# A change to a kernel

A Trainium2 kernel in raw Bass. Each change is traced through the code before it is run; then its result is given, and at the end why.

## The inputs

The reference program's inputs, by name, type and shape:

~~~text
L0_attn_x: float32 [8, 1024, 128]
L0_attn_W: float32 [128, 384]
L0_attn_b: float32 [384]
L0_ffn_wqkv: float32 [2, 128, 1536]
L0_ffn_q_scale: float32 [2, 64]
L0_ffn_k_scale: float32 [2, 64]
L0_ffn_wo: float32 [2, 512, 128]
L0_ffn_ln_g: float32 [2, 128]
L0_ffn_ln_b: float32 [2, 128]
L0_ffn_w1: float32 [2, 128, 682]
L0_ffn_b1: float32 [2, 682]
L0_ffn_w2: float32 [2, 341, 128]
L0_ffn_b2: float32 [2, 128]
~~~

## The kernel

This version passes the check below. Parts that the changes do not touch are left out, as marked.

~~~python
import concourse.bass as bass
from concourse import mybir
from contextlib import ExitStack
P = 128
BATCH = 8
SEQ = 1024
DIM = 128
TPB = SEQ // P
TILES = BATCH * TPB
DEPTH = 2
HEADS = 8
DH = 64
INNER = HEADS * DH
WINDOW = 64
HALF = DH // 2
HID = int(DIM * 4 * 2 / 3)
# ... lines 17 to 19 left out
GT = 4
GROUPS = TILES // GT
BANK = 512
SLOTS = TILES + 2
LN_EPS = 1e-5
NORM_MIN2 = 1e-24
ATT_SCALE = float(DIM) ** -0.5
QK_SCALE = 8.0
NEG = -3.0e38
BAND_NEG = -1.0e26
WA_LOADS, WF_LOADS = 6, 12
DMA = 16
REGION = 14848
def build_program(nc, x, W, b, wqkv, q_scale, k_scale, wo, ln_g, ln_b, w1, b1, w2, b2, xpos, out):
# ... lines 34 to 36 left out
    mm, tr = nc.tensor.matmul, nc.tensor.transpose
    with ExitStack() as ctx:
# ... lines 39 to 42 left out
        xs = sb("xs", [P, TILES, DIM])
        ys = sb("ys", [P, BATCH * (TPB + 1), DIM])
        ident = sb("ident", [P, P])
        identb = sb("identb", [P, P], bf16)
        causal = sb("causal", [P, P], bf16)
        band = sb("band", [P, 3, BANK], bf16)
# ... lines 49 to 52 left out
        w_in = sb("w_in", [P, 3 * DIM])
        b_col = sb("b_col", [P, 2])
# ... lines 55 to 69 left out
        st = sb("st", [P, TPB, 6])
        mv = sb("mv", [P, TPB, 2])
        rstd = sb("rstd", [P, TPB])
        xn = part(TPB, DIM)
        xT = part(SEQ)
# ... lines 75 to 78 left out
        pT = part(SEQ)
        o_sb = part(TPB, DIM)
# ... lines 81 to 86 left out
        rstd3 = sb("rstd3", [P, 2, 3])
        nmean3 = sb("nmean3", [P, 2, 3])
# ... lines 89 to 91 left out
        w_o = sb("w_o", [P, INNER // P, DIM])
        base = sb("base", [P, TPB, 4, DH])
        tab = sb("tab", [P, TPB, 4, DH])
        qks = sb("qks", [P, 4, DH])
        w_qkv_hi = sb("w_qkv_hi", [P, 3 * INNER], f32r)
        w_qkv_lo = sb("w_qkv_lo", [P, 3 * INNER], f32r)
        hT_hi = sb("hT_hi", [P, 2, P], f32r)
        hT_lo = sb("hT_lo", [P, 2, P], f32r)
        part(2 * DIM)
# ... lines 101 to 104 left out
        wqT = part(2, HEADS // 2, P)
        wkT = part(HEADS // 2, 2 * P)
        part(BANK)
# ... lines 108 to 111 left out
        oT = part(HEADS // 2, P)
        ss = sb("ss", [P, 2, 2 * HEADS])
        sums = sb("sums", [P, 2 * HEADS, 2])
        rr = sb("rr", [P, 2 * HEADS])
        q_nrm = part(INNER)
        h_in = part(2, DIM)
        wnegmax = sb("wnegmax", [P, HEADS])
        wrowsum = sb("wrowsum", [P, 2, HEADS])
        hc = part(2, GT, DIM)
        used[0] = 2 * DIM + 2 * INNER + 4 * INNER + 2 * INNER
# ... lines 122 to 124 left out
        w_2 = sb("w_2", [P, NB, DIM])
        w_1_hi = sb("w_1_hi", [P, 2 * HID], f32r)
        w_1_lo = sb("w_1_lo", [P, 2 * HID], f32r)
# ... lines 128 to 131 left out
        used[0] = 6 * SEQ
# ... lines 133 to 138 left out
        st2 = sb("st2", [P, GT, 6])
        mv2 = sb("mv2", [P, GT, 2])
        rstd2 = sb("rstd2", [P, 2, GT])
        nmr2 = sb("nmr2", [P, 2, GT])
        PS = ctx.enter_context(nc.psum_tensor("PS", [P, 8 * BANK], f32))
# ... lines 144 to 150 stand in the diff
            vs_lo1 o_ps ot_ok wo_ps q_turned k_turned hc_ld0 hc_ld1 c_step c_mv c_part c_rs c_hn c_t_ps c_hT c_hi c_lo
            c_g_ps c_gel c_hid c_out_ps c_out_free f_step f_mv f_part f_rs f_app f_add f_end stored a_y a_rinv updated ones""".split()
        S = {n: sem(n) for n in names}
        def h_loaded(l, t, u):
            return S[f"h_ld{u}"], 4 * DMA * (l * (TILES // 2) + (t >> 1) + 1)
        def hi_shifted(l, t, u):
            return S[f"vs_hi{u}"], DMA * (l * (TILES // 2) + (t >> 1) + 1)
        def lo_shifted(l, t, u):
            return S[f"vs_lo{u}"], DMA * (l * (TILES // 2 - u) + (t >> 1) + 1)
        def group_loaded(l, g, u):
            return S[f"hc_ld{u}"], 4 * DMA * (l * (GROUPS // 2) + (g >> 1) + 1)
        def group_rows(g):
            return ys[:, (g >> 1) * (TPB + 1) + 1 + (g & 1) * GT:(g >> 1) * (TPB + 1) + 1 + (g & 1) * GT + GT, :]
# ... lines 164 to 167 left out
        def hidden(gu, m):
            return hid_tail[:, gu] if m == NB - 1 else hid[:, gu * (NB - 1) + m]
        def bounded(v, low, high):
            return v.with_bounds(min_val=low, max_val=high)
        def yslot(t):
# ... lines 173 to 183 stand in the diff
            sp.dma_start(bv_all[:], b[2 * DIM:3 * DIM].partition_broadcast(P)).then_inc(S["w_in_ld"], DMA)
            def load(done, pairs):
                for dst, src in pairs:
                    sp.dma_start(dst, src, allow_slow_non_contiguous=True).then_inc(S[done], DMA)
            def load_attention_weights(l):
                at = bass.ds(l, 1)
                loads = [(w_qkv[:], wqkv[at].rearrange("a c n -> (a c) n")),
                         (w_o[:], wo[at].rearrange("a (k c) n -> (a c) k n", c=P))]
                for s, scale in enumerate((q_scale, k_scale)):
                    loads.append((qks[:, s, :], scale[at].rearrange("a c -> (a c)").partition_broadcast(P)))
                    loads.append((qks[:, 2 + s, :], scale[at].rearrange("a c -> (a c)").partition_broadcast(P)))
                assert len(loads) == WA_LOADS
                load("wa_ld", loads)
            def load_ff_weights(l):
# ... lines 198 to 201 left out
                         (w_2[TAIL:TAIL + 1, 2, :], b2[at]),
                         (ln_cols[:, 0:1], ln_g[at].rearrange("a c -> c a")),
                         (ln_cols[:, 1:2], ln_b[at].rearrange("a c -> c a"))]
                for s in range(2):
                    for m, (o, n) in enumerate(HBLK):
# ... lines 207 to 218 stand in the diff
                    sp.dma_start(base[:, :, s, h:h + HALF], xpos[:, :, s, HALF - h:DH - h]).then_inc(S["consts"], DMA)
            load_ff_weights(0)
            def shifted(l, t, u, free=None):
                s = yslot(t)
                if free is not None:
                    sp.wait_ge(S["xt_ps"], free)
                sp.dma_start(h_in[:, u, 0:DIM // 2], ys[:, bass.ds(s, 1), 0:DIM // 2]).then_inc(S[f"h_ld{u}"], DMA)
                sp.dma_start(h_in[P // 8:P, u, DIM // 2:], ys[P // 8 - 1:P - 1, bass.ds(s, 1), DIM // 2:]).then_inc(S[f"h_ld{u}"], DMA)
                sp.dma_start(h_in[1:P // 8, u, DIM // 2:], ys[0:P // 8 - 1, bass.ds(s, 1), DIM // 2:]).then_inc(S[f"h_ld{u}"], DMA)
                sp.dma_start(h_in[0:1, u, DIM // 2:], ys[P - 1:P, bass.ds(s - 1, 1), DIM // 2:]).then_inc(S[f"h_ld{u}"], DMA)
            def values_own(l, t):
                k, u = t % 4, t % 2
                sp.wait_ge(S["v_ok"], l * TILES + t + 1)
                sp.dma_start(wvs[u * WINDOW:(u + 1) * WINDOW, u, :], wv[0:WINDOW, k, :]).then_inc(S[f"vs_hi{u}"], DMA)
            def values_on(l, t):
                k, u = t % 4, t % 2
                sp.wait_ge(S["v_ok"], l * TILES + t + 1)
                if t:
                    sp.wait_ge(S["o_ps"], l * TILES + t)
                sp.dma_start(wvs[u * WINDOW:(u + 1) * WINDOW, 1 - u, :], wv[WINDOW:P, k, :]).then_inc(S[f"vs_lo{u}"], DMA)
            def shifted_group(l, bt, gu):
                s = bt * (TPB + 1) + 1 + gu * GT
                sp.dma_start(hc[:, gu, :, 0:DIM // 2], ys[:, bass.ds(s, GT), 0:DIM // 2]).then_inc(S[f"hc_ld{gu}"], DMA)
                sp.dma_start(hc[P // 8:P, gu, :, DIM // 2:], ys[P // 8 - 1:P - 1, bass.ds(s, GT), DIM // 2:]).then_inc(S[f"hc_ld{gu}"], DMA)
                sp.dma_start(hc[1:P // 8, gu, :, DIM // 2:], ys[0:P // 8 - 1, bass.ds(s, GT), DIM // 2:]).then_inc(S[f"hc_ld{gu}"], DMA)
                sp.dma_start(hc[0:1, gu, :, DIM // 2:], ys[P - 1:P, bass.ds(s - 1, GT), DIM // 2:]).then_inc(S[f"hc_ld{gu}"], DMA)
            for l in range(0, DEPTH):
                sp.wait_ge(S["h_go"], l + 1)
# ... lines 247 to 253 left out
                for t in range(TILES):
# ... lines 255 to 258 left out
                    if t == 40:
                        sp.wait_ge(S["updated"], l * TILES + 4 * GT)
                        shifted_group(l, 0, 0)
                        shifted_group(l, 0, 1)
                    if l and t == 2:
                        sp.wait_ge(S["stream"], 2 * l + 1)
                        load_ff_weights(l)
                def groups_of(bt):
                    for gu in range(2):
                        sp.wait_ge(S["c_t_ps"], l * GROUPS + 2 * bt + gu - 1)
                        shifted_group(l, bt, gu)
                        if l == DEPTH - 1 and 2 * bt + gu >= 8:
                            store(2 * bt + gu - 8)
                def store(g):
                    if g < GROUPS - 2:
                        sp.wait_ge(S["f_add"], g + 1)
                    else:
                        sp.wait_ge(S["f_end"], g - (GROUPS - 2) + 1)
                    sp.dma_start(out_t[g >> 1][:, (g & 1) * GT:(g & 1) * GT + GT, :], group_rows(g)).then_inc(S["stored"], DMA)
                for bt in range(1, BATCH):
                    groups_of(bt)
                    if bt == 1 and l + 1 < DEPTH:
                        sp.wait_ge(S["wo_ps"], (l + 1) * TILES)
                        load_attention_weights(l + 1)
            for g in range(GROUPS - 8, GROUPS):
                store(g)
            sp.wait_ge(S["stored"], DMA * GROUPS)
        @block.gpsimd
# ... lines 287 to 336 stand in the diff
                pool.tensor_tensor(r, mv3[:, u, :, 1], eps[:, 0:3], ALU.add).then_inc(S["pool_step"], 1)
                pool.tensor_tensor(m, mv3[:, u, :, 0], neg_one[:, 0:3], ALU.mult).then_inc(S["pool_step"], 1)
                pool.wait_ge(S["pool_step"], step + 2)
                pool.tensor_tensor(r, r, half_neg[:, 0:3], ALU.pow).then_inc(S["pool_step"], 1)
                pool.wait_ge(S["pool_step"], step + 3)
                pool.tensor_tensor(m, m, r, ALU.mult).then_inc(S["ln_rs"], 1)
            for s in range(4):
                slot_norms(s, s % 2, s - 2 if s > 2 else None)
# ... lines 345 to 350 stand in the diff
                    halves = lambda a: a.rearrange("p (h two d) -> p h two d", two=2, d=HALF)
                    return pool.tensor_tensor(halves(rsum[:, s * INNER:(s + 1) * INNER]), halves(terms[:, s, 0, :]),
                                              halves(terms[:, s, 1, :])[:, :, ::-1, :], ALU.add)
                def q_added(t):
# ... lines 355 to 371 left out
                def k_normed(t):
# ... lines 373 to 377 left out
                    pool.tensor_tensor(k_rot.rearrange("p (h d) -> p h d", d=DH), rsum[:, INNER:].rearrange("p (h d) -> p h d", d=DH),
                                       rr[:, HEADS:].unsqueeze(2).broadcast_to([P, HEADS, DH]), ALU.mult).then_inc(S["k_ok"], 1)
                for t in range(TILES + 1):
# ... lines 381 to 386 left out
                    if l == 0 and t == 0:
                        slot_norms(SLOTS - 1, 1, SLOTS - 3)
                def final_rstd(g):
# ... lines 390 to 394 left out
                    pool.tensor_tensor(m, mv2[:, :, 0], neg_one[:, 0:GT], ALU.mult).then_inc(S["f_part"], 1)
# ... lines 396 to 398 left out
                    pool.tensor_tensor(m, m, r, ALU.mult).then_inc(S["f_rs"], 1)
                def final_add(g):
                    pool.wait_ge(S["f_app"], g + 1)
                    pool.tensor_tensor(group_rows(g), group_rows(g), xs[:, g * GT:(g + 1) * GT, :], ALU.add).then_inc(S["f_add"], 1)
                def group_rstd(g):
# ... lines 404 to 408 left out
                    pool.tensor_tensor(fnm[:], fmv[:, :, 0], neg_one[:, 0:GT], ALU.mult).then_inc(S["c_part"], 1)
# ... lines 410 to 412 left out
                    pool.tensor_tensor(fnm[:], fnm[:], frs[:], ALU.mult).then_inc(S["c_rs"], 1)
# ... lines 414 to 418 left out
                        final_rstd(g - 4)
            for g in range(GROUPS - 4, GROUPS):
                final_rstd(g)
                final_add(g - 2)
# ... lines 423 to 435 stand in the diff
                else:
                    done = A(kT[:, u, c], bank(ps), ACT.Identity, bias=b_col[:, 1:2])
                done.then_inc(S["ch_a"], 1)
            def first_exps(g, i):
                n, u = (i + 1) * P, i % 2
                act.wait_ge(S["a_nm"], g + 1)
                A(prob[:, u, 0:n], PS[:, u * 2 * BANK:u * 2 * BANK + n], ACT.Exp,
                  bias=negmax[:, u:u + 1], accum_out=rowsum[:, u:u + 1]).then_inc(S["a_exp"], 1)
            def o_apply(t, i, slot):
                u = (i + 1) % 2
                act.wait_ge(S["ln_rs"], slot)
                A(o_sb[:, i % TPB, :], o_sb[:, i % TPB, :], ACT.Identity, bias=nmean3[:, u, O:O + 1],
                  scale=rstd3[:, u, O:O + 1]).then_inc(S["a_oap"], 1)
            def first_h():
                act.wait_ge(S["xt_ps"], 1)
                A(hT_hi[:, 0, :], bank(7, P), ACT.Copy).then_inc(S["h_hi"], 1)
            def first_attention(bt, u, first=False, last=False):
                for i in range(TPB):
                    g = bt * TPB + i
                    act.wait_ge(S["a_pt"], g + 1)
                    n = min((i + 1) * P, BANK)
# ... lines 457 to 466 stand in the diff
                    act.wait_ge(S["a_pv"], g + 1)
                    A(o_sb[:, i, :], bank(6, DIM), ACT.Copy, scale=rinv[:, i % 2:i % 2 + 1]).then_inc(S["a_o"], 1)
            for j in range(6):
                piece_out(0, 0, j, j)
            first_exps(0, 0)
            first_attention(0, 0, first=True)
            first_attention(1, 1)
            for p in range(1, BATCH // 2 - 1):
                first_attention(2 * p, 0)
                first_attention(2 * p + 1, 1)
            first_attention(BATCH - 2, 0)
            first_attention(BATCH - 1, 1, last=True)
            o_apply(TILES - 2, TPB - 2, TILES)
            for l in range(0, DEPTH):
                def h_evac(t):
# ... lines 482 to 484 left out
                    A(hT_hi[:, t % 2, :], bank(6, P), ACT.Copy).then_inc(S["h_hi"], 1)
                def square(t, s):
# ... lines 487 to 490 left out
                    A(sq[:, s * INNER:(s + 1) * INNER], bank(s), ACT.Square).then_inc(S["k_sq" if s else "q_sq"], 1)
                def v_evac(t, k):
# ... lines 493 to 498 left out
                    A(wv[:, k, :], bank(2), ACT.Copy).then_inc(S["v_ok"], 1)
                def exps(t, r):
                    G, u = l * TILES + t, t % 2
                    act.wait_ge(S["mx_ok"], 2 * G + r + 1)
                    for g in range(HEADS // 2):
                        h = 2 * g + r
                        last = A(wprob[:, r, g, :], bank(3 + r, P, g * P), ACT.Exp, bias=wnegmax[:, h:h + 1],
                                 accum_out=wrowsum[:, u, 4 * r + g:4 * r + g + 1])
                    last.then_inc(S["probs"], 1)
                def q_evac(t):
                    act.wait_ge(S["q_turned"], l * TILES + t + 1)
                    A(wqT[:, t % 2], bank(5).rearrange("p (g c) -> p g c", c=P), ACT.Copy).then_inc(S["q_t"], 1)
                def k_evac(t):
                    u = t % 2
                    act.wait_ge(S["k_turned"], l * TILES + t + 1)
                    A(wkT[:, :, u * P:(u + 1) * P], bank(6).rearrange("p (g c) -> p g c", c=P), ACT.Copy).then_inc(S["k_t"], 1)
                def pt_evac(t, r):
                    act.wait_ge(S["pt_ps"], 2 * (l * TILES + t) + r + 1)
                    A(wpT[:, r].rearrange("p g c -> p (g c)"), bank(turned[r]), ACT.Copy).then_inc(S["pt_ok"], 1)
                def ot_evac(t):
                    act.wait_ge(S["o_ps"], l * TILES + t + 1)
                    A(oT, bank(7), ACT.Copy).then_inc(S["ot_ok"], 1)
                def here(t):
                    return 0 <= t < TILES
                def slot(t):
                    if t == TILES:
                        act.wait_ge(S["wf_ld"], DMA * WF_LOADS * (l + 1))
# ... lines 526 to 548 left out
                def hT_evac(g):
                    act.wait_ge(S["c_t_ps"], l * GROUPS + g + 1)
                    A(hcT, bank(2 if g else 0), ACT.Identity, bias=ln_cols[:, 1:2], scale=ln_cols[:, 0:1]).then_inc(S["c_hT"], 1)
                    act.wait_ge(S["c_hT"], l * GROUPS + g + 1)
                    A(hcT_hi[:], hcT, ACT.Copy).then_inc(S["c_hi"], 1)
                def gelus(g, blocks):
                    for m in blocks:
                        o, n = HBLK[m]
                        act.wait_ge(S["c_g_ps"], NB * (l * GROUPS + g) + m + 1)
                        A(gel[0:n, m, :], bank(up_banks(g, m)[1])[0:n], ACT.Gelu, bias=b_1[0:n, 1, m:m + 1]).then_inc(S["c_gel"], 1)
                def final_apply(g, tiles=range(GT)):
                    act.wait_ge(S["f_rs"], g + 1)
                    rows = group_rows(g)
                    for i in tiles:
                        last = A(rows[:, i, :], rows[:, i, :], ACT.Identity, bias=nmr2[:, g & 1, i:i + 1], scale=rstd2[:, g & 1, i:i + 1])
                    if i == GT - 1:
                        last.then_inc(S["f_app"], 1)
                def group_norm(g):
                    act.wait_ge(S["c_rs"], l * GROUPS + g + 1)
                    for i in range(GT):
                        last = A(hc[:, g & 1, i, :], hc[:, g & 1, i, :], ACT.Identity, bias=fnm[:, i:i + 1], scale=frs[:, i:i + 1])
# ... lines 570 to 579 left out
                def next_h():
                    act.wait_ge(S["xt_ps"], (l + 1) * TILES + 1)
                    A(hT_hi[:, 0, :], bank(0, P), ACT.Copy).then_inc(S["h_hi"], 1)
                def next_square(s):
                    act.wait_ge(S["ss_sum"], (l + 1) * TILES)
                    act.wait_ge(S["k_ps" if s else "q_ps"], (l + 1) * TILES + 1)
                    A(sq[:, s * INNER:(s + 1) * INNER], bank(s), ACT.Square).then_inc(S["k_sq" if s else "q_sq"], 1)
# ... lines 587 to 609 left out
        def _(dve):
# ... lines 611 to 614 left out
            def stats(dst_mv, dst_st, tiles, n, base_count, s="c_step", k=0):
                for i in range(n):
                    last = V.bn_stats(dst_st[:, i, :], tiles(i))
                last.then_inc(S[s], 1)
                wait_then_go(S[s], base_count + 1, k)
                for i in range(n):
# ... lines 621 to 650 stand in the diff
            def weights_part(i, l=0):
                c = slice((i % 3) * INNER, (i % 3 + 1) * INNER)
                if i < 3:
                    V.tensor_copy(w_qkv_hi[:, c], w_qkv[:, c]).then_inc(S["w_part"], 1)
                else:
                    dve.wait_ge(S["w_part"], 6 * l + i - 2)
                    V.tensor_tensor(w_qkv_lo[:, c], w_qkv[:, c], w_qkv_hi[:, c].bitcast(f32), ALU.subtract).then_inc(S["w_part"], 1)
            def first_low():
# ... lines 659 to 666 stand in the diff
                                PS[:, (i % 2) * 2 * BANK:(i % 2) * 2 * BANK + (i + 1) * P], AX.X, ALU.max,
                                negate=True).then_inc(S["a_nm"], 1)
            def x1_sum(bt, i, t):
                dve.wait_ge(S["a_oap"], t + 1)
                V.tensor_tensor(xt_(bt, i), xt_(bt, i), o_sb[:, i, :], ALU.add).then_inc(S["x1_step"], 1)
            def slot_stats(u, o=None, n=None, y=None):
# ... lines 673 to 679 left out
                if y is not None:
                    t, bt, i = y
                    wait_then_go(S["x1_step"], t + 1, 1)
                    last = V.bn_stats(st3[:, u, Y, :], xt_(bt, i))
                if last is not None:
                    last.then_inc(S["ln_step"], 1)
            def slot_aggr(s, u, which, count):
                wait_then_go(S["ln_step"], count)
                for k in which:
                    last = V.bn_aggr(mv3[:, u, k, :], st3[:, u, k, :])
                last.then_inc(S["ln_mv"], 1)
            def slot_apply(dst, src, u, k):
                return V.tensor_scalar(dst, src, mv3[:, u, k, 0:1], rstd3[:, u, k:k + 1], ALU.subtract, ALU.mult)
            def first_attention(bt, u, first=False, more=True, last=False):
                if more:
                    dve.wait_ge(S["x_ld"], DMA * (bt + 3))
                for i in range(TPB):
                    g = bt * TPB + i
                    def back(k):
                        if first and i < k:
                            return None
                        return (bt, i - k) if i >= k else (bt - 1, i - k + TPB)
                    dve.wait_ge(S["a_exp"], g + 1)
# ... lines 703 to 708 stand in the diff
                    o, y = back(1), back(4)
                    if more or o or y:
                        slot_stats(i % 2, o and (g - 1, o[1]), (bt + 2, i) if more else None, y and (g - 4, *y))
                    if back(3):
                        x1_sum(*back(3), g - 3)
                    if not last and i >= 6:
                        v_out(bt + 1, 1 - u, i - 6, 7)
                    normed = (bt + 2, i - 1) if i else (bt + 1, TPB - 1)
                    has_n = (more if i else not last and not first)
                    if has_n or back(5):
                        dve.wait_ge(S["ln_rs"], g)
                    if has_n:
                        if i in (1, 5):
                            dve.wait_ge(S["ch_ps"], 8 * (bt + 1) + (i + 3) // 4)
                        slot_apply(xn[:, normed[1], :], xt_(*normed), (i - 1) % 2, N).then_inc(S["a_xn"], 1)
                    if back(5):
                        slot_apply(yt_(*back(5)), xt_(*back(5)), (i - 1) % 2, Y).then_inc(S["a_y"], 1)
                    which = [k for k, has in ((O, o), (N, more), (Y, y)) if has]
                    slot_aggr(g, i % 2, which, g + 1)
                    if bt == BATCH - 2:
                        table_part(i)
# ... lines 730 to 741 stand in the diff
            first_attention(BATCH - 2, 0, more=False)
            first_attention(BATCH - 1, 1, more=False, last=True)
            first_low()
            T, B1 = TILES, BATCH - 1
            slot_stats(0, (T - 1, TPB - 1), None, (T - 4, B1, TPB - 4))
            slot_aggr(T, 0, (O, Y), T + 1)
            dve.wait_ge(S["w_part"], 6)
            dve.wait_ge(S["tab_part"], TPB)
            dve.sem_inc(S["wa_hi"], 1)
            dve.sem_inc(S["wa_lo"], 1)
            dve.sem_inc(S["tab_ok"], 1)
            def last_sums():
                for k in (3, 2):
                    x1_sum(B1, TPB - k, T - k)
                dve.wait_ge(S["ln_rs"], T)
                slot_apply(yt_(B1, TPB - 5), xt_(B1, TPB - 5), 1, Y).then_inc(S["a_y"], 1)
                V.memset(wkT[:, :, 2 * P - WINDOW:], 0.0).then_inc(S["dve_step"], 1)
                V.memset(wvs[WINDOW:P, 0, :], 0.0).then_inc(S["dve_step"], 1)
                dve.wait_ge(S["dve_step"], 2)
                dve.sem_inc(S["stream"], 1)
                x1_sum(B1, TPB - 1, T - 1)
                dve.wait_ge(S["ln_rs"], T + 1)
                slot_apply(yt_(B1, TPB - 4), xt_(B1, TPB - 4), 0, Y).then_inc(S["a_y"], 1)
                wait_then_go(S["x1_step"], T, 1)
                for k, at in ((3, Y), (2, N), (1, O)):
                    last = V.bn_stats(st3[:, 1, at, :], xt_(B1, TPB - k))
                last.then_inc(S["ln_step"], 1)
                slot_aggr(T + 1, 1, (O, N, Y), T + 2)
            def last_norms():
                dve.wait_ge(S["ln_rs"], T + 2)
# ... lines 772 to 774 left out
            for l in range(0, DEPTH):
                dve.wait_ge(S["tab_ok"], l + 1)
                def ff_weights():
                    dve.wait_ge(S["wf_ld"], DMA * WF_LOADS * (l + 1))
                    V.tensor_copy(w_1_hi[:], w_1[:]).then_inc(S["wf_hi"], 1)
                    dve.wait_ge(S["wf_hi"], l + 1)
                    V.tensor_tensor(w_1_lo[:], w_1[:], w_1_hi[:].bitcast(f32), ALU.subtract).then_inc(S["wf_lo"], 1)
                def h_low(t):
                    dve.wait_ge(S["h_hi"], l * TILES + t + 1)
                    V.tensor_tensor(hT_lo[:, t % 2, :], bank(6, P), hT_hi[:, t % 2, :].bitcast(f32), ALU.subtract).then_inc(S["h_t"], 1)
# ... lines 785 to 793 left out
                def rotate(t, s):
# ... lines 795 to 798 left out
                    V.tensor_tensor(terms[:, s].rearrange("p a (h d) -> p a h d", d=DH),
                                    bank(s).rearrange("p (h d) -> p h d", d=DH).unsqueeze(1).broadcast_to([P, 2, HEADS, DH]),
                                    tab[:, i, s::2, :].unsqueeze(2).broadcast_to([P, 2, HEADS, DH]),
                                    ALU.mult).then_inc(S["k_rot" if s else "q_rot"], 1)
                def q_normed(t):
# ... lines 804 to 808 left out
                    V.tensor_tensor(q_nrm.rearrange("p (h d) -> p h d", d=DH), rsum[:, 0:INNER].rearrange("p (h d) -> p h d", d=DH),
                                    rr[:, 0:HEADS].unsqueeze(2).broadcast_to([P, HEADS, DH]), ALU.mult).then_inc(S["q_ok"], 1)
# ... lines 811 to 815 left out
                def probs_norm(t, r):
# ... lines 817 to 821 left out
                    V.tensor_tensor(wprob[:, r], wprob[:, r], wrinv.unsqueeze(2).broadcast_to([P, 4, P]), ALU.mult).then_inc(S["pn_ok"], 1)
                def residual(t):
# ... lines 824 to 826 left out
                    V.tensor_tensor(yt, yt, bank(7, DIM), ALU.add).then_inc(S["updated"], 1)
# ... lines 828 to 860 left out
                def group_stats(g, gu):
# ... lines 862 to 864 left out
                    stats(fmv, fst, lambda i: hc[:, gu, i, :], GT, l * GROUPS + g, k=gu).then_inc(S["c_mv"], 1)
# ... lines 866 to 871 left out
                def group_low(g):
                    dve.wait_ge(S["c_hi"], l * GROUPS + g + 1)
                    V.tensor_tensor(hcT_lo[:], hcT, hcT_hi[:].bitcast(f32), ALU.subtract).then_inc(S["c_lo"], 1)
# ... lines 875 to 879 left out
                def gate(g, gu, m):
                    o, n = HBLK[m]
                    dve.wait_ge(S["c_gel"], NB * (l * GROUPS + g) + m + 1)
                    V.scalar_tensor_tensor(out=hidden(gu, m)[0:n], in0=bank(up_banks(g, m)[0])[0:n], scalar=b_1[0:n, 0, m:m + 1],
                                           in1=gel[0:n, m, :], op0=ALU.add, op1=ALU.mult).then_inc(S["c_hid"], 1)
                def group_residual(g, gu, end=False):
# ... lines 886 to 893 left out
                    V.tensor_tensor(yg, yg, bank(down_bank(l, g)).rearrange("p (i c) -> p i c", c=DIM), ALU.add).then_inc(S["c_out_free"], 1)
                def final_stats(g):
                    wait_then_go(S["c_out_free"], 2 + l * GROUPS + g + 1, 2)
                    rows = group_rows(g)
# ... lines 898 to 907 left out
                def next_low(t):
                    dve.wait_ge(S["h_hi"], (l + 1) * TILES + t + 1)
                    V.tensor_tensor(hT_lo[:, t, :], bank(6 if t else 0, P), hT_hi[:, t, :].bitcast(f32), ALU.subtract).then_inc(S["h_t"], 1)
                def next_rotate(s):
                    dve.wait_ge(S["k_sq" if s else "q_sq"], (l + 1) * TILES + 1)
                    dve.wait_ge(S["k_sum" if s else "q_sum"], (l + 1) * TILES)
                    V.tensor_tensor(terms[:, s].rearrange("p a (h d) -> p a h d", d=DH),
                                    bank(s).rearrange("p (h d) -> p h d", d=DH).unsqueeze(1).broadcast_to([P, 2, HEADS, DH]),
                                    tab[:, 0, s::2, :].unsqueeze(2).broadcast_to([P, 2, HEADS, DH]),
                                    ALU.mult).then_inc(S["k_rot" if s else "q_rot"], 1)
# ... lines 918 to 925 left out
                def next_parts(g):
                    if g == 4:
                        dve.wait_ge(S["wa_ld"], DMA * WA_LOADS * (l + 2))
# ... lines 929 to 941 left out
                def gslot(g, gu, first=False, after=2):
# ... lines 943 to 945 left out
                    if first:
# ... lines 947 to 949 left out
                        dve.sem_inc(S["stream"], 1)
# ... lines 951 to 975 left out
                dve.sem_inc(S["h_go"], 1)
                if l + 1 < DEPTH:
                    dve.wait_ge(S["w_part"], 6 * (l + 2))
                    dve.wait_ge(S["tab_part"], TPB * (l + 2))
                    dve.sem_inc(S["wa_hi"], 1)
                    dve.sem_inc(S["wa_lo"], 1)
                    dve.sem_inc(S["tab_ok"], 1)
# ... lines 983 to 991 left out
                if l + 1 < DEPTH:
                    dve.sem_inc(S["stream"], 1)
                else:
                    final_stats(GROUPS - 1)
                    final_aggr(GROUPS - 1)
                    for g in (GROUPS - 2, GROUPS - 1):
                        dve.wait_ge(S["f_app"], g + 1)
                        V.tensor_tensor(group_rows(g), group_rows(g), xs[:, g * GT:(g + 1) * GT, :], ALU.add).then_inc(S["f_end"], 1)
        @block.tensor
        def _(pe):
            def three_passes(o, a_hi, a_lo, b_hi, b_lo):
# ... lines 1003 to 1010 stand in the diff
                    pe.wait_ge(S["a_xn"], TPB * q + 4 * (j + 1))
                    if not alone:
                        pe.wait_ge(*((S["ch_a"], 6 * q + 1) if j else (S["ch_v"], 2 * q)))
                    for i in range(4):
                        done = tr(bank(ps, P, i * P), xn[:, 4 * j + i, :], ident[:])
# ... lines 1016 to 1024 stand in the diff
                    for i in range(4):
                        done = mm(bank(ps, DIM, i * DIM), xT[:, (4 * h + i) * P:(4 * h + i + 1) * P],
                                  w_in[:, 2 * DIM:3 * DIM], start=True, stop=True)
                done.then_inc(S["ch_ps"], 1)
            def first_scores(g, i, u, early=False):
                if not early:
                    pe.wait_ge(S["a_exp"], g - 1)
                n, b0 = (i + 1) * P, (i % 2) * 2 * BANK
                for c in range(0, n, BANK):
                    w = min(BANK, n - c)
                    mm(PS[:, b0 + c:b0 + c + w], qT[:, u, i * P:(i + 1) * P], kT[:, u, c:c + w],
                       start=True, stop=c + w < n)
                mm(PS[:, b0 + i * P:b0 + n], identb[:], causal[:], start=False, stop=True).then_inc(S["a_sc"], 1)
            def first_attention(bt, u, first=False, last=False):
                for i in range(TPB):
                    g = bt * TPB + i
                    if i + 1 < TPB:
                        first_scores(g + 1, i + 1, u, early=first and i == 0)
                    elif not last:
                        pe.wait_ge(S["ch_a"], 6 * (bt + 1) + 6)
                        first_scores(g + 1, 0, 1 - u)
                    pe.wait_ge(S["a_exp"], g + 1)
                    for j in range(i + 1):
                        done = tr(bank(4 + j // 4, P, (j % 4) * P), prob[:, i % 2, j * P:(j + 1) * P], ident[:])
                    done.then_inc(S["a_pt"], 1)
                    if not last:
                        piece(bt + 1, 1 - u, i, 7)
                    if i == 0:
                        pe.wait_ge(S["ch_v"], 2 * bt + 2)
                    pe.wait_ge(S["a_pt_a"], g + 1)
                    if last and i == TPB - 1:
                        pe.wait_ge(*h_loaded(0, 0, 0))
                        tr(bank(7, P), h_in[:, 0, :], ident[:]).then_inc(S["xt_ps"], 1)
                    if i >= 4:
                        pe.wait_ge(S["a_pt_v"], bt * 4 + i - 3)
                    if not (first and i == 0):
                        pe.wait_ge(S["a_o"], g)
                    for j in range(i + 1):
# ... lines 1063 to 1069 stand in the diff
            first_attention(0, 0, first=True)
            first_attention(1, 1)
            for p in range(1, BATCH // 2 - 1):
                first_attention(2 * p, 0)
                first_attention(2 * p + 1, 1)
            first_attention(BATCH - 2, 0)
            first_attention(BATCH - 1, 1, last=True)
            for l in range(0, DEPTH):
                pe.wait_ge(*((S["wa_lo"], l + 1) if l else (S["w_part"], 6)))
                def xt(t):
# ... lines 1080 to 1085 left out
                    tr(bank(6, P), h_in[:, u, :], ident[:]).then_inc(S["xt_ps"], 1)
                def qkv(t, n):
# ... lines 1088 to 1096 left out
                    c = slice(n * INNER, (n + 1) * INNER)
                    three_passes(bank(n), hT_hi[:, u, :], hT_lo[:, u, :], w_qkv_hi[:, c], w_qkv_lo[:, c]).then_inc(S[("q_ps", "k_ps", "v_ps")[n]], 1)
                def turn_q(t):
# ... lines 1100 to 1103 left out
                    for c in range(INNER // P):
                        last = tr(bank(5, P, c * P), q_nrm[:, c * P:(c + 1) * P], ident[:])
                    last.then_inc(S["q_turned"], 1)
                def turn_k(t):
# ... lines 1108 to 1111 left out
                    for c in range(INNER // P):
                        last = tr(bank(6, P, c * P), k_rot[:, c * P:(c + 1) * P], ident[:])
                    last.then_inc(S["k_turned"], 1)
                def turn_probs(t, r):
# ... lines 1116 to 1121 left out
                    for g in range(HEADS // 2):
                        last = tr(bank(turned[r], P, g * P), wprob[:, r, g, :], ident[:])
                    last.then_inc(S["pt_ps"], 1)
                def values(t):
# ... lines 1126 to 1131 left out
                    for g in range(HEADS // 2):
                        for win in range(2):
                            for r in range(2):
                                h, rows = 2 * g + r, slice(r * DH, (r + 1) * DH)
# ... lines 1136 to 1139 left out
                def wscores(t):
# ... lines 1141 to 1145 left out
                    tiles = [(win, r, slice(win * WINDOW, (win + 1) * WINDOW), slice(r * DH, (r + 1) * DH))
                             for win in range(2) for r in range(2)]
                    for win, r, q, rows in tiles:
                        kind = 0 if win or u else 2 if t % TPB == 0 else 1
# ... lines 1150 to 1237 left out
                def next_xt(t):
                    pe.wait_ge(*h_loaded(l + 1, t, t))
                    pe.wait_ge(*((S["c_hid"], NB * ((l + 1) * GROUPS - 1) + 2) if t else (S["c_out_free"], 2 + (l + 1) * GROUPS - 3)))
                    tr(bank(6 if t else 0, P), h_in[:, t, :], ident[:]).then_inc(S["xt_ps"], 1)
                def next_qk(n):
# ... lines 1243 to 1247 left out
                    three_passes(bank(n), hT_hi[:, 0, :], hT_lo[:, 0, :], w_qkv_hi[:, c], w_qkv_lo[:, c]).then_inc(S[("q_ps", "k_ps")[n]], 1)
# ... lines 1249 to 1272 left out
def xpos_tables():
# ... lines 1274 to 1279 left out
    base = (half_idx + f(0.4 * DH)) / f(1.4 * DH)
# ... lines 1281 to 1284 left out
    rows = [np.concatenate([cos * scale * q8] * 2, -1), np.concatenate([cos / scale] * 2, -1),
# ... lines 1286 to 1305 left out
~~~

## The check

Each version is built for the chip and then run in the instruction-level simulator with its race detector on. The run must end, and the outputs must be finite and agree with the reference within bounds. A version can fail by a data race, a semaphore race, a deadlock, NaN or inf, wrong values, a read of memory that it has not written, or a refusal by the build. The simulator fills memory that was never written with NaN and refuses most reads of bytes that still belong to an earlier tile. The race detector takes semaphore waits and drains, with what follows from them, as order. Queue order serves between TensorE's matmuls and transposes, except in the row-tile case below; on another engine it does not order a compute instruction's write after an earlier compute instruction's read, whatever the distance. It also counts as data races, when nothing orders them, two engines on one PSUM bank and 32-partition quadrant, reads included; two matmuls from different row tiles of one tiling mode into one bank and quadrant; and two Pool instructions in which different Q7 cores both read or both write the same 16 partitions, the cores being counted from each operand's start partition. A wait on an engine's compute instruction covers its earlier compute instructions. Most reads of SBUF or PSUM bytes last written under another tensor's name are refused, padding included.

## Change 1, to the kernel above

~~~diff
--- before.py
+++ after.py
@@ -144,7 +144,7 @@
         def bank(n, cols=BANK, off=0):
             return PS[:, n * BANK + off:n * BANK + off + cols]
         turned = (5, 2)
-        names = """consts iota0 h_go w_in_ld tab_part w_part wa_ld wf_ld x_ld zeroed n_step n_mv n_rstd ln_step ln_mv ln_rs x1_step a_xn ch_ps
+        names = """consts iota0 h_go w_in_ld w_in_ok ch_hi ch_lo x_first band_ok tab_part w_part wa_ld wf_ld x_ld zeroed n_step n_mv n_rstd ln_step ln_mv ln_rs x1_step a_xn ch_ps
             ch_a ch_v a_sc a_nm a_exp a_pt a_pt_a a_pt_v a_pv a_o a_oap a_bcol dve_step pool_step stream h_ld0
             h_ld1 xt_ps h_hi h_t wa_hi wa_lo wf_hi wf_lo tab_ok q_ps k_ps v_ps q_sq k_sq ss_sum ss_ok rr_ok q_ok
             q_rot k_rot q_sum k_sum k_ok q_t k_t sc_ps mx_ok probs pt_ps pt_ok rinv_ok pn_ok v_ok vs_hi0 vs_hi1 vs_lo0
@@ -173,11 +173,15 @@
             if isinstance(t, int):
                 return t + t // TPB + 1
             return bounded(t + (t >> 3) + 1, 1, BATCH * (TPB + 1) - 1)
+        xT_hi, xT_lo = w_qkv_hi[:, 0:SEQ], w_qkv_lo[:, 0:SEQ]
+        w_in_hi, w_in_lo = w_1_hi[:, 0:2 * DIM], w_1_lo[:, 0:2 * DIM]
         block = ctx.enter_context(nc.Block())
         x_t = x.rearrange("b (i p) c -> b p i c", p=P)
         out_t = out.rearrange("b (i p) c -> b p i c", p=P)
         @block.sync
         def _(sp):
+            sp.dma_start(xs[:, 0:GT, :], x_t[0][:, 0:GT, :]).then_inc(S["x_first"], DMA)
+            sp.dma_start(xs[:, GT:TPB, :], x_t[0][:, GT:TPB, :]).then_inc(S["x_ld"], DMA)
             sp.dma_start(w_in[:], W).then_inc(S["w_in_ld"], DMA)
             sp.dma_start(b_col[:], b[0:2 * DIM].rearrange("(s c) -> c s", s=2),
                          allow_slow_non_contiguous=True).then_inc(S["w_in_ld"], DMA)
@@ -207,12 +211,10 @@
                         loads.append((b_1[0:n, s, m:m + 1], b1[at, s * HID + o:s * HID + o + n].rearrange("a c -> c a")))
                 assert len(loads) == WF_LOADS
                 load("wf_ld", loads)
-            for n in range(BATCH):
-                if n:
-                    sp.wait_ge(S["x_ld"], DMA * n)
+            for n in range(1, BATCH):
+                sp.wait_ge(S["x_ld"], DMA * n)
                 sp.dma_start(xs[:, n * TPB:(n + 1) * TPB, :], x_t[n]).then_inc(S["x_ld"], DMA)
-                if n == 0:
-                    load_attention_weights(0)
+            load_attention_weights(0)
             sp.dma_start(base[:, :, 0:2, :], xpos[:, :, 0:2, :]).then_inc(S["consts"], DMA)
             for s in (2, 3):
                 for h in (0, HALF):
@@ -287,50 +289,48 @@
         def _(pool):
             pool.memset(ident[:], 0.0).then_inc(S["iota0"], 1)
             pool.memset(causal[:], 0.0).then_inc(S["iota0"], 1)
-            pool.memset(band[:], 0.0).then_inc(S["iota0"], 1)
             pool.memset(half_neg[:], -0.5)
             pool.memset(neg_one[:], -1.0)
             pool.memset(sums[:], NORM_MIN2)
             pool.memset(mv3[:], 0.0)
             pool.memset(eps[:], LN_EPS).then_inc(S["zeroed"], 1)
-            pool.memset(ys[:, :, :].rearrange("p (n i) c -> p n i c", n=BATCH)[:, :, 0, :], 0.0).then_inc(S["zeroed"], 1)
-            pool.wait_ge(S["iota0"], 3)
+            pool.wait_ge(S["iota0"], 2)
             pool.affine_select(out=ident[:], in_=ident[:], compare_op=ALU.not_equal, fill=1.0, base=0,
                                pattern=[[-1, P]], channel_multiplier=1).then_inc(S["iota0"], 1)
             pool.affine_select(out=causal[:], in_=causal[:], compare_op=ALU.is_ge, fill=NEG, base=0,
                                pattern=[[-1, P]], channel_multiplier=1).then_inc(S["zeroed"], 1)
-            n = 4
-            for lo in (0, WINDOW):
-                for kind, own in ((0, 1), (1, 0), (2, 0)):
-                    rows = band[lo:lo + WINDOW, kind, :].rearrange("p (h s c) -> p h s c", h=HEADS // 2, c=WINDOW)
-                    pool.wait_ge(S["iota0"], n)
-                    pool.affine_select(out=rows[:, :, own, :], in_=rows[:, :, own, :], compare_op=ALU.is_ge, fill=BAND_NEG, base=0,
-                                       pattern=[[0, HEADS // 2], [-1, WINDOW]], channel_multiplier=1).then_inc(S["iota0"], 1)
-                    n += 1
-                    if kind < 2:
-                        pool.affine_select(out=rows[:, :, 1 - own, :], in_=rows[:, :, 1 - own, :], compare_op=ALU.is_ge,
-                                           fill=BAND_NEG, base=0, pattern=[[0, HEADS // 2], [1, WINDOW]],
-                                           channel_multiplier=-1).then_inc(S["iota0"], 1)
-                    else:
-                        pool.memset(rows[:, :, 1 - own, :], BAND_NEG).then_inc(S["iota0"], 1)
-                    n += 1
-            pool.wait_ge(S["iota0"], n)
-            pool.sem_inc(S["zeroed"], 1)
             def rsqrt(dst, src, wait, done, n):
                 pool.wait_ge(S[wait[0]], wait[1])
                 pool.tensor_tensor(dst, src, eps[:, 0:n], ALU.add).then_inc(S["pool_step"], 1)
                 pool.wait_ge(S["pool_step"], pstep(1))
                 pool.tensor_tensor(dst, dst, half_neg[:, 0:n], ALU.pow).then_inc(S[done], 1)
-            POOL_A = 2 + 3 * SLOTS
             def pstep(k):
                 return pcount[0] + k
             pcount = [0]
-            pool.wait_ge(S["zeroed"], 5)
-            for n in range(2):
+            pool.memset(band[:], 0.0).then_inc(S["iota0"], 1)
+            pool.memset(ys[:, :, :].rearrange("p (n i) c -> p n i c", n=BATCH)[:, :, 0, :], 0.0).then_inc(S["iota0"], 1)
+            pool.wait_ge(S["zeroed"], 3)
+            for n, cols in enumerate((slice(0, GT), slice(GT, TPB), slice(0, TPB))):
                 pcount[0] = n
-                rsqrt(rstd[:], mv[:, :, 1], ("n_mv", n + 1), "n_rstd", TPB)
+                rsqrt(rstd[:, cols], mv[:, cols, 1], ("n_mv", n + 1), "n_rstd", cols.stop - cols.start)
+            def band_part(k, s):
+                pool.wait_ge(S["ln_rs"], s + 1)
+                lo, kind, own, n = (k // 3) * WINDOW, k % 3, (1, 0, 0)[k % 3], 5 + 2 * k
+                rows = band[lo:lo + WINDOW, kind, :].rearrange("p (h s c) -> p h s c", h=HEADS // 2, c=WINDOW)
+                pool.wait_ge(S["iota0"], n)
+                pool.affine_select(out=rows[:, :, own, :], in_=rows[:, :, own, :], compare_op=ALU.is_ge, fill=BAND_NEG, base=0,
+                                   pattern=[[0, HEADS // 2], [-1, WINDOW]], channel_multiplier=1).then_inc(S["iota0"], 1)
+                if kind < 2:
+                    pool.affine_select(out=rows[:, :, 1 - own, :], in_=rows[:, :, 1 - own, :], compare_op=ALU.is_ge,
+                                       fill=BAND_NEG, base=0, pattern=[[0, HEADS // 2], [1, WINDOW]],
+                                       channel_multiplier=-1).then_inc(S["iota0"], 1)
+                else:
+                    pool.memset(rows[:, :, 1 - own, :], BAND_NEG).then_inc(S["iota0"], 1)
+                pool.wait_ge(S["iota0"], n + 2)
+                if k == 5:
+                    pool.sem_inc(S["band_ok"], 1)
             def slot_norms(s, u, applied):
-                r, m, step = rstd3[:, u, :], nmean3[:, u, :], 2 + 3 * s
+                r, m, step = rstd3[:, u, :], nmean3[:, u, :], 3 + 3 * s
                 if applied is not None:
                     pool.wait_ge(S["a_oap"], applied)
                 pool.wait_ge(S["ln_mv"], s + 1)
@@ -345,6 +345,8 @@
             for p in range(2, SLOTS // 2 - 1):
                 for u in range(2):
                     slot_norms(2 * p + u, u, 2 * p + u - 2)
+                    if 4 <= p < 7:
+                        band_part(2 * (p - 4) + u, 2 * p + u)
             slot_norms(SLOTS - 2, 0, SLOTS - 4)
             for l in range(0, DEPTH):
                 def rotated(s):
@@ -423,13 +425,14 @@
         @block.scalar
         def _(act):
             A = act.activation
-            act.wait_ge(S["zeroed"], 5)
+            act.wait_ge(S["zeroed"], 3)
             A(warm[:], eps[:, 0:1], ACT.Exp)
             act.wait_ge(S["a_bcol"], 1)
             def piece_out(q, u, j, ps):
                 act.wait_ge(S["ch_ps"], 8 * q + j + 1)
                 c = slice((j % 2) * BANK, (j % 2 + 1) * BANK)
                 if j < 2:
+                    A(xT_hi[:, c], bank(ps), ACT.Copy).then_inc(S["ch_hi"], 1)
                     done = A(xT[:, c], bank(ps), ACT.Copy)
                 elif j < 4:
                     done = A(qT[:, u, c], bank(ps), ACT.Identity, bias=b_col[:, 0:1], scale=ATT_SCALE)
@@ -457,10 +460,10 @@
                     A(pT[:, 0:n], bank(4, n), ACT.Copy).then_inc(S["a_pt_a"], 1)
                     if last and i == TPB - 1:
                         first_h()
+                    if not (last and i == TPB - 1):
+                        first_exps(g + 1, (i + 1) % TPB)
                     if not last and i < 6:
                         piece_out(bt + 1, 1 - u, i, 7)
-                    if not (last and i == TPB - 1):
-                        first_exps(g + 1, (i + 1) % TPB)
                     if not (first and i < 2):
                         o_apply(g - 2, (i - 2) % TPB, g)
                     act.wait_ge(S["a_rinv"], g + 1)
@@ -621,30 +624,45 @@
                     last = V.bn_aggr(dst_mv[:, i, :], dst_st[:, i, :])
                 return last
             dve.sem_inc(S["c_out_free"], 2)
-            dve.wait_ge(S["w_in_ld"], 3 * DMA)
-            V.tensor_scalar(b_col[:, 0:1], b_col[:, 0:1], ATT_SCALE, None, ALU.mult).then_inc(S["a_bcol"], 1)
-            dve.wait_ge(S["iota0"], 4)
-            V.tensor_copy(identb[:], ident[:]).then_inc(S["zeroed"], 1)
-            dve.wait_ge(S["zeroed"], 5)
             xt_ = lambda bt, i: xs[:, bass.ds(bt * TPB + i, 1), :].rearrange("p a c -> p (a c)")
             yt_ = lambda bt, i: ys[:, bass.ds(bt * (TPB + 1) + 1 + i, 1), :].rearrange("p a c -> p (a c)")
+            def x_low(q, h):
+                c = slice(h * BANK, (h + 1) * BANK)
+                dve.wait_ge(S["ch_hi"], 2 * q + h + 1)
+                dve.wait_ge(S["ch_a"], 6 * q + h + 1)
+                V.tensor_tensor(xT_lo[:, c], xT[:, c], xT_hi[:, c].bitcast(f32), ALU.subtract).then_inc(S["ch_lo"], 1)
             def v_out(q, u, j, ps):
                 dve.wait_ge(S["ch_ps"], 8 * q + 7 + j)
                 V.tensor_tensor(v_sb[:, u, j * BANK:(j + 1) * BANK].rearrange("p (i c) -> p i c", c=DIM),
                                 bank(ps).rearrange("p (i c) -> p i c", c=DIM),
                                 bv_all[:].unsqueeze(1).broadcast_to([P, 4, DIM]), ALU.add).then_inc(S["ch_v"], 1)
+            def first_stats(h):
+                dve.wait_ge(S["x_ld" if h else "x_first"], DMA)
+                stats(mv[:, h * GT:(h + 1) * GT], st[:, h * GT:(h + 1) * GT], lambda i: xs[:, h * GT + i, :], GT, h, "n_step").then_inc(S["n_mv"], 1)
             def sequence_stats(n):
                 dve.wait_ge(S["x_ld"], DMA * (n + 1))
-                stats(mv, st, lambda i: xs[:, n * TPB + i, :], TPB, n, "n_step").then_inc(S["n_mv"], 1)
-            def sequence_norm(n):
-                dve.wait_ge(S["n_rstd"], n + 1)
-                for i in range(TPB):
+                stats(mv, st, lambda i: xs[:, n * TPB + i, :], TPB, n + 1, "n_step").then_inc(S["n_mv"], 1)
+            def sequence_norm(n, tiles=range(TPB)):
+                dve.wait_ge(S["n_rstd"], n + 2 if n else tiles[0] // GT + 1)
+                for i in tiles:
                     if n and i in (0, 4):
                         dve.wait_ge(S["ch_ps"], 1 + i // 4)
                     V.tensor_scalar(xn[:, i, :], xs[:, n * TPB + i, :], mv[:, i, 0:1], rstd[:, i:i + 1],
                                     ALU.subtract, ALU.mult).then_inc(S["a_xn"], 1)
-            sequence_stats(0)
-            sequence_norm(0)
+            dve.wait_ge(S["iota0"], 3)
+            V.tensor_copy(identb[:], ident[:]).then_inc(S["zeroed"], 1)
+            dve.wait_ge(S["zeroed"], 3)
+            first_stats(0)
+            first_stats(1)
+            sequence_norm(0, range(0, GT))
+            sequence_norm(0, range(GT, TPB))
+            dve.wait_ge(S["w_in_ld"], 3 * DMA)
+            V.tensor_copy(w_in_hi, w_in[:, 0:2 * DIM]).then_inc(S["w_in_ok"], 1)
+            dve.wait_ge(S["w_in_ok"], 1)
+            V.tensor_tensor(w_in_lo, w_in[:, 0:2 * DIM], w_in_hi.bitcast(f32), ALU.subtract).then_inc(S["w_in_ok"], 1)
+            V.tensor_scalar(b_col[:, 0:1], b_col[:, 0:1], ATT_SCALE, None, ALU.mult).then_inc(S["a_bcol"], 1)
+            for h in range(2):
+                x_low(0, h)
             sequence_stats(1)
             def table_part(i):
                 V.tensor_tensor(tab[:, i], base[:, i], qks[:], ALU.mult).then_inc(S["tab_part"], 1)
@@ -659,8 +677,6 @@
                 dve.wait_ge(S["h_hi"], 1)
                 V.tensor_tensor(hT_lo[:, 0, :], bank(7, P), hT_hi[:, 0, :].bitcast(f32), ALU.subtract).then_inc(S["h_t"], 1)
             sequence_norm(1)
-            for j in range(2):
-                v_out(0, 0, j, 6 + j)
             def first_rowmax(g, i):
                 dve.wait_ge(S["a_sc"], g + 1)
                 V.tensor_reduce(negmax[:, i % 2:i % 2 + 1],
@@ -703,6 +719,8 @@
                     V.reciprocal(rinv[:, i % 2:i % 2 + 1], rowsum[:, i % 2:i % 2 + 1]).then_inc(S["a_rinv"], 1)
                     if not (last and i == TPB - 1):
                         first_rowmax(g + 1, (i + 1) % TPB)
+                    if not last and i in (1, 2):
+                        x_low(bt + 1, i - 1)
                     if i >= 4:
                         dve.wait_ge(S["a_pt"], g + 1)
                         V.tensor_copy(pT[:, BANK:(i + 1) * P], bank(5, (i + 1) * P - BANK)).then_inc(S["a_pt_v"], 1)
@@ -730,12 +748,15 @@
                     if bt == BATCH - 1 and i < 6:
                         weights_part(i)
             first_rowmax(0, 0)
+            for j in range(2):
+                v_out(0, 0, j, 6 + j)
             first_attention(0, 0, first=True)
             first_attention(1, 1)
             for p in range(1, BATCH // 2 - 1):
                 first_attention(2 * p, 0)
                 first_attention(2 * p + 1, 1)
             dve.wait_ge(S["a_y"], 2 * TPB)
+            dve.wait_ge(S["band_ok"], 1)
             dve.sem_inc(S["h_go"], 1)
             dve.wait_ge(S["consts"], 5 * DMA)
             dve.wait_ge(S["wa_ld"], DMA * WA_LOADS)
@@ -1003,8 +1024,7 @@
                 mm(o, a_hi, b_hi, start=True, stop=False)
                 mm(o, a_hi, b_lo, start=False, stop=False)
                 return mm(o, a_lo, b_hi, start=False, stop=True)
-            pe.wait_ge(S["zeroed"], 5)
-            pe.wait_ge(S["w_in_ld"], 3 * DMA)
+            pe.wait_ge(S["zeroed"], 3)
             def piece(q, u, j, ps, alone=False):
                 h = j % 2
                 if j < 2:
@@ -1016,9 +1036,10 @@
                 elif j < 6:
                     if not alone or j == 2:
                         pe.wait_ge(S["ch_a"], 6 * q + j)
-                    s = (j - 2) // 2
-                    done = mm(bank(ps), w_in[:, s * DIM:(s + 1) * DIM], xT[:, h * BANK:(h + 1) * BANK],
-                              start=True, stop=True)
+                    pe.wait_ge(S["ch_lo"], 2 * q + h + 1)
+                    s, c = (j - 2) // 2, slice(h * BANK, (h + 1) * BANK)
+                    n = slice(s * DIM, (s + 1) * DIM)
+                    done = three_passes(bank(ps), w_in_hi[:, n], w_in_lo[:, n], xT_hi[:, c], xT_lo[:, c])
                 else:
                     if not alone:
                         pe.wait_ge(*((S["ch_v"], 2 * q + 1) if h else (S["ch_a"], 6 * q + 6)))
@@ -1063,7 +1084,15 @@
                         done = mm(bank(6, DIM), pT[:, j * P:(j + 1) * P], v_sb[:, u, j * DIM:(j + 1) * DIM],
                                   start=(j == 0), stop=(j == i))
                     done.then_inc(S["a_pv"], 1)
+            def keep_busy(n):
+                for _ in range(n):
+                    tr(bank(7, P), ident[:], ident[:])
+            keep_busy(16)
             for j in range(8):
+                if j == 2:
+                    keep_busy(6)
+                    pe.wait_ge(S["w_in_ld"], 3 * DMA)
+                    pe.wait_ge(S["w_in_ok"], 2)
                 piece(0, 0, j, j, alone=True)
             pe.wait_ge(S["ch_a"], 6)
             first_scores(0, 0, 0, early=True)
~~~

### Trace

1. Hunks in order.
 - Names: w_in_ok, ch_hi, ch_lo, x_first, band_ok.
 - Aliases: xT_hi/xT_lo on w_qkv_hi/lo columns 0:1024; w_in_hi/lo on w_1_hi/lo columns 0:256.
 - SP: x block 0 goes first in two halves (x_first, x_ld); the n loop starts at 1; attention weights load after it.
 - Pool: the band memset moves later and the ys memset moves to iota0, `zeroed` totals 3, three rsqrt calls, band_part between slots 8 to 13, slot step base 3, POOL_A removed.
 - ACT: extra xT_hi copy; first_exps before piece_out.
 - DVE: x_low, first_stats, split norm, w_in split, later v_out, band_ok before h_go.
 - PE: three_passes for q/k, keep_busy on bank 7, moved w_in_ld wait.

2. Does `zeroed` still mean one state? Increments: eps memset, causal select, identb copy, total 3. Every waiter (DVE, ACT, PE, Pool) asks for 3, so all have landed. The identb copy waits iota0 ≥ 3. Increments 1 and 2 are the ident and causal memsets, which Pool waits for; the third is the ident select, ahead of the band memset on Pool. The eps increment covers the earlier memsets of half_neg, neg_one, sums and mv3. Pool's own wait for 3 needs only the DVE copy, which needs no later Pool work. Closed.

3. Band counts. After the band memset (4) and ys memset (5), band_part k waits 5+2k and its two instructions bring 7+2k. k=0 waits 5, ends at 7; k=3 waits 11, ends at 13; k=5 waits 15, ends at 17, then band_ok. The loop gives p=4,u=0: k=0, s=8; p=6,u=1: k=5, s=13.
 Could the start-64 rows (k=3..5) collide with start-0 Pool instructions through differing Q7 cores? `pool.wait_ge(S["ln_rs"], s + 1)` waits for the final instruction of slot_norms(s), and `pool.wait_ge(S["iota0"], n + 2)` fences the end. The pair inside shares a start partition and touches disjoint columns. The Trainium GPSIMD page states that consecutive Pool instructions are no barrier between cores; these waits are the needed fence.

4. Who now guards ys zero rows and band for later readers? DVE waits band_ok before `h_go`; SP's shifted loads follow h_go, and PE's layer work waits on w_part 6 from later DVE work. The ys memset is covered by iota0 5 inside band_part. DVE's earlier ys writes use rows bt*9+1 and up, disjoint from row 0 of each nine. DVE stops for band_ok after bt=5, while Pool reaches slot 13 long before; no cycle.

5. Pool steps: rsqrt n=0,1,2 wait pool_step 1,2,3, with n_mv 1,2,3. slot_norms(0) then has step 3; three increments per slot fit 3+3s. Whether hidden lines use POOL_A is not printed; every printed use of pool_step goes through pstep or step.

6. x loads. x_first reaches 16 for tiles 0..3; x_ld 16 means tiles 4..7, then n=1 waits 16 and gives 32, and n=7 gives 128. sequence_stats(1) waits 32; first_attention(0) waits 48, which is n=2. Only one x_ld DMA is in flight at a time, as the DMA page asks for a shared semaphore.

7. Normalisation. n_step waits are 1, 2, 3. Norm tiles 0..3 wait n_rstd 1, tiles 4..7 wait 2, sequence 1 waits 3. Does the third rsqrt overwrite rstd while norm 0 reads? It waits n_mv 3, from DVE work after norm 0. Does sequence_stats(1) write st over earlier bn_aggr reads? DVE has waited n_rstd 2, which follows n_mv 2. Its bn_aggr writes mv after waiting n_step 3, whose bn_stats follows norm 0. xn rewrites wait ch_ps 1 and 2.

8. Startup order as a deadlock question. DVE norms, splits w_in (w_in_ok 1, 2), scales b_col (a_bcol), then x_low(0,0). ACT waits a_bcol, then evacuates pieces 0 and 1, raising ch_hi 1,2 and ch_a 1,2. x_low gives ch_lo 1,2. PE pieces 0 and 1 need only a_xn; piece 2 needs w_in_ok 2, ch_a 2, ch_lo 1; piece 3 needs ch_lo 2. Nothing waits backwards.
 The late v_out: first_rowmax(0,0) needs a_sc 1, issued after ch_a 6, independent of v. Could PE overwrite bank 7 before v_out(0,0,1,7) reads it? piece(1,1,0,7) waits ch_v 2. Bank 6 is guarded by `2 * bt + 2` = 2.

9. keep_busy writes bank 7 from ident, after zeroed 3. Nobody reads it before piece 7 starts with start=True, and TensorE queue order serves. Closed.

10. Loop dependencies, bt=0, q=1. ACT i=0: exps(1) waits a_nm 2, from DVE rowmax in i=0 after PE's scores(1), early. Then piece_out j=0 gives ch_hi 3, ch_a 7. DVE i=1 runs rowmax(2), then x_low(1,0) waits ch_hi 3, ch_a 7 and gives ch_lo 3. PE i=2 piece waits ch_a 8, ch_lo 3; i=3 waits ch_a 9, ch_lo 4, produced in DVE i=2 after ACT i=1. DVE's a_sc waits are served at each PE iteration's start, before that piece. In bt=6, x_low(7,1) gives ch_lo 16, as piece(7) asks. The last block has no pieces and no x_low.
 The exps move writes prob and rowsum parity of g-1: a_pt g+1 and a_nm g+2 (after the reciprocal) close both.

11. Reuse of split buffers. ACT writes xT_hi and xT for q+1 after ch_ps 8(q+1)+1, behind all PE reads of q, and PE's ch_lo waits put x_low(q) before that too. x_low(q+1) writing xT_lo waits ch_hi of q+1, hence the same chain. weights_part(0) writes w_qkv_hi at bt=7, i=0 after a_exp 57; its scores follow piece 5 of q=7 on PE. ff_weights overwrite w_1_hi later still. Slices keep the parent tensor's name and fit: 1024 of 1536, 256 of 682.

12. Legality. three_passes gets a 128-column f32r stationary and 512-column moving operand into one bank, within the one-bank limit of the Trainium PSUM page; the hi and lo tensors are produced as f32r by ACT copy and DVE ops, as hT_hi/hT_lo are. x_low's two SBUF inputs both start at partition 0. No tensor is added, only semaphores. Three passes leave the lo-by-lo product out of the q and k values.

13. Forecast: no fault is found. The riskiest new access is aliasing xT_hi onto w_qkv_hi, overwritten by weights_part; the a_exp 57 wait, behind piece 5 on PE, closes it. Residual doubt is the removed POOL_A in unprinted lines.

Verdict before the run: it passes the check (chance of passing: 87 in 100).

### Result

The version passed the check. It also gave the right result on a Trainium2 chip.

## Why change 1 passed

A near version failed with a data race:

~~~text
RaceCondition: Serialization hazard (Pool instruction with Q7 core 4 reading SBUF partitions 64-79 then Pool instruction with Q7 core 0 reading SBUF partitions 64-79): the earlier instruction is Pool instruction #76 and engine Pool is only synchronized with Pool instructions through #75 when the current instruction issues; two Q7 cores both reading, or both writing, the same 16 SBUF partitions at the same time can corrupt data and hang the Pool engine (seen on trn2 hardware). Make the Pool engine wait for the earlier instruction's completion before it issues the current one.
Earlier instruction:
[cut]
~~~

From that version to this one:

~~~diff
--- before.py
+++ after.py
@@ -314,5 +314,6 @@
                 pcount[0] = n
                 rsqrt(rstd[:, cols], mv[:, cols, 1], ("n_mv", n + 1), "n_rstd", cols.stop - cols.start)
-            def band_part(k):
+            def band_part(k, s):
+                pool.wait_ge(S["ln_rs"], s + 1)
                 lo, kind, own, n = (k // 3) * WINDOW, k % 3, (1, 0, 0)[k % 3], 5 + 2 * k
                 rows = band[lo:lo + WINDOW, kind, :].rearrange("p (h s c) -> p h s c", h=HEADS // 2, c=WINDOW)
@@ -326,6 +327,6 @@
                 else:
                     pool.memset(rows[:, :, 1 - own, :], BAND_NEG).then_inc(S["iota0"], 1)
+                pool.wait_ge(S["iota0"], n + 2)
                 if k == 5:
-                    pool.wait_ge(S["iota0"], n + 2)
                     pool.sem_inc(S["band_ok"], 1)
             def slot_norms(s, u, applied):
@@ -346,5 +347,5 @@
                     slot_norms(2 * p + u, u, 2 * p + u - 2)
                     if 4 <= p < 7:
-                        band_part(2 * (p - 4) + u)
+                        band_part(2 * (p - 4) + u, 2 * p + u)
             slot_norms(SLOTS - 2, 0, SLOTS - 4)
             for l in range(0, DEPTH):
~~~

The version holds because every change of operand start partition on Pool is fenced. For k of 3 and above, `lo` is `WINDOW`, so `band[lo:lo + WINDOW, kind, :]` starts at partition 64 and core 0 serves partitions 64-79. The `slot_norms` instructions start at partition 0, where core 4 serves those partitions.

Two waits order the pair. On entry, `pool.wait_ge(S["ln_rs"], s + 1)` waits for the last instruction of `slot_norms(s)`, the multiply that increments `ln_rs`; a wait on an engine's compute instruction covers its earlier compute instructions. On exit, `pool.wait_ge(S["iota0"], n + 2)` now runs for every k, before the next `slot_norms`.

The near version lacked the entry wait and had the exit wait only for k == 5. Its message names core 4 reading 64-79, then core 0 reading 64-79, with Pool synchronized only through #75 when #76 was the earlier instruction. That direction, start 0 then start 64, matches the missing entry wait; the pair is likely the multiply closing `slot_norms` and the next `affine_select`. The exit direction for k of 3 and 4 was open by the code as well, but no message shows it. The rule comes from the message: Pool must wait for the earlier instruction's completion.

The trace in hindsight. Step 3 decided it: it asked about the start-64 rows against start-0 Pool instructions and closed both sides with the two waits that the near version lacked or had only for k == 5. Its counts hold: 7 + 2k after each part, 17 after k=5, s=13 last.

Step 4 is false in "disjoint from row 0 of each nine" only if other writers existed; the printed `yt_` rows start at bt*9+1, so it stands. 

Step 5 rested on left-out lines for `POOL_A`; the passing build settles that doubt, which step 13 kept open.

To carry over. When Pool work on rows starting at partition 64 is moved between Pool work starting at partition 0, check for a completion wait on both sides of it, since the Q7 cores are counted from each operand's start partition.
